# A change to a kernel

A Trainium2 kernel in raw Bass. Each change is traced through the code before it is run; then its result is given, and at the end why.

## The inputs

From the reference program:

~~~python
kernel_name = 'mk_flamingo_gated_d1_seqx_r4_c4e83a'
~~~

The reference program's inputs, by name, type and shape:

~~~text
x: float32 [8, 512, 256]
ctx_1024: float32 [8, 512, 256]
g_xattn: float32 [1]
g_ffn: float32 [1]
L0_xattn_Wq: float32 [256, 256]
L0_xattn_Wk: float32 [256, 256]
L0_xattn_Wv: float32 [256, 256]
L0_xattn_Wo: float32 [256, 256]
L0_ffn_Wg: float32 [256, 8]
L0_ffn_bg: float32 [8]
L0_ffn_W1: float32 [8, 256, 256]
L0_ffn_b1: float32 [8, 256]
L0_ffn_W2: float32 [8, 256, 256]
L0_ffn_b2: float32 [8, 256]
~~~

## The kernel

This version passes the check below. Parts that the changes do not touch are left out, as marked.

~~~python
from contextlib import ExitStack
import concourse.bass as bass
from concourse import mybir
ALU = mybir.AluOpType
ACT = mybir.ActivationFunctionType
AX = mybir.AxisListType
F32 = mybir.dt.float32
BF16 = mybir.dt.bfloat16
I32 = mybir.dt.int32
U32 = mybir.dt.uint32
P = 128
D = 256
KC = D // P
H = 16
EPS = 1e-5
GB = 4
# ... lines 17 to 22 stand in the diff
C_TOK = C_TRI8 + 64
C_NUM = C_TOK + 32
C_BLK = C_NUM + E * 32
C_END = C_BLK + 4
def wait(eng, sem, value):
    if isinstance(value, int) and value <= 0:
        return
    eng.wait_ge(sem, value)
# ... lines 31 to 35 left out
class Steps:
    def __init__(self, eng, sem, call, per_call):
        self.eng, self.sem, self.base, self.per, self.at = eng, sem, call * per_call, per_call, 0
    def then(self, ins, passed=None):
        ins.then_inc(self.sem, 1)
        self.at += 1
        assert self.at <= self.per
        if passed is None:
# ... lines 44 to 50 stand in the diff
    region = P + tokens
    blocks = tiles + E - 1
    x_v = x.rearrange("(p j) d -> p j d", p=P)
    rows = nc.dram_tensor("routed_rows", (E * region, ROW), F32).ap()
    with ExitStack() as stack:
        def sb(name, shape, dt=F32):
            return stack.enter_context(nc.sbuf_tensor("sb_" + name, shape, dt))
        def ps(name, shape):
            return stack.enter_context(nc.psum_tensor("ps_" + name, shape, F32))
# ... lines 60 to 68 stand in the diff
        b2_sb = sb("b2", [P, E, D])
        gates = sb("gates", [P, 2])
        tg = sb("tg", [P, 2])
        tri = sb("tri", [P, P], BF16)
        ones = sb("ones", [P, P], BF16)
        neg_half = sb("neg_half", [P, 2])
        x_sb = sb("x", [P, tiles, D])
        ct = sb("ct", [P, KC, 2, P])
        st = sb("st", [P, 2, 6])
# ... lines 78 to 85 stand in the diff
        qt = sb("qt", [P, 32, H])
        kt = sb("kt", [P, 32, H])
        vt = sb("vt", [P, 32, H])
# ... lines 89 to 95 left out
        at = sb("at", [P, 2, GB, 4, H])
        om = sb("om", [P, 2, H, 32])
        cn = sb("cn", [P, 2, H, H])
        ot = sb("ot", [P, KC, 2, P])
# ... lines 100 to 106 stand in the diff
        lw = sb("lw", [P, 2])
        oh = sb("oh", [P, 2, E])
        oh_b = sb("oh_b", [P, 2, E], BF16)
        base = sb("base", [P, E])
        rb = sb("rb", [P, 2, E])
        tot = sb("tot", [P, 2, E])
# ... lines 113 to 126 left out
        lap_d = sb("lap_d", [P, 2, 32], BF16)
        skip = sb("skip", [P, 64])
# ... lines 129 to 134 left out
        xbt = [sb(f"xbt_{i}", [P, KC, P]) for i in range(2)]
        ht = [sb(f"ht_{i}", [P, KC, P]) for i in range(2)]
        yo = [sb(f"yo_{i}", [P, D]) for i in range(2)]
# ... lines 138 to 154 stand in the diff
        qt_out, kt_out, vt_out = sem("qt_out"), sem("kt_out"), sem("vt_out")
        kb_done, vb_done = sem("kb_done"), sem("vb_done")
        score_done = sem("score_done")
        max_done, sub_done, exp_done = sem("max_done"), sem("sub_done"), sem("exp_done")
        at_done, at_out = sem("at_done"), sem("at_out")
        sum_done, inv_done, rt_done = sem("sum_done"), sem("inv_done"), sem("rt_done")
        av_done = sem("av_done")
# ... lines 162 to 168 stand in the diff
        pad_in = sem("pad_in")
        tab_step, tab_done = sem("tab_step"), sem("tab_done")
# ... lines 171 to 177 left out
        ident = cst[:, C_ID:C_ID + P]
        block = stack.enter_context(nc.Block())
        def slots(eng, pre, slot):
            pre()
            slot(0)
            slot(1)
            with eng.Fori(2, pairs - 1) as k:
                slot(k)
            slot(pairs - 1)
            slot(pairs)
            slot(pairs + 1)
        def has(k, shift):
            return not isinstance(k, int) or 0 <= k + shift < pairs
# ... lines 191 to 198 left out
        def fetch_w1(eng, b, q):
            ex = eng.value_load(tab[0:1, 1, bass.ds(b, 1)], min_val=0, max_val=E - 1)
            wait(eng, gelu_done, b - RING + 1)
# ... lines 202 to 219 stand in the diff
            def load(n):
                if has(n, 1):
                    load_x(n + 1)
# ... lines 223 to 229 stand in the diff
            sp.wait_ge(consts_ok, 1)
            sp.dma_start(rows.rearrange("(e r) w -> r e w", e=E)[0:P],
                         pad_row[:].unsqueeze(1).broadcast_to([P, E, ROW])).then_inc(pad_in, 16)
            sp.dma_start(w2_sb[:], w2).then_inc(late_in, 16)
            sp.dma_start(b2_sb[:].rearrange("p e d -> p (e d)"), b2.partition_broadcast(P)).then_inc(late_in, 16)
# ... lines 235 to 237 left out
            sp.wait_ge(tab_done, 1)
            sp.wait_ge(routed, 32 * pairs)
            sp.wait_ge(pad_in, 16)
            def fetch(b, q, turn):
                row = sp.value_load(tab[0:1, 0, bass.ds(b, 1)], min_val=0, max_val=(E - 1) * region + tokens)
                wait(sp, yf_done, b - RING + 1)
                sp.dma_start(xb[q][:], rows[bass.ds(row, P), :]).then_inc(xb_in[q], 16)
                if not isinstance(b, int) or b >= RING:
                    fetch_w1(sp, b, q)
            block_slots(sp, fetch, 0)
            for i in range(2):
# ... lines 249 to 281 stand in the diff
                                        y[:, T8 * g:T8 * (g + 1), :].rearrange("p t h -> p (t h)"), ident)
# ... lines 283 to 289 stand in the diff
                wait(pe, vt_out, n)
                wait(pe, ot_out, n - 1)
                transpose_y(y_v, 1, vt_done)
            def transpose_q(n):
                pe.wait_ge(yq_out, n + 1)
                pe.wait_ge(kt_out, n + 1)
                wait(pe, at_out, 2 * n - 1)
                transpose_y(y_q, 0, qt_done)
# ... lines 298 to 310 stand in the diff
            def transpose_a(n, more):
                for s in range(2):
# ... lines 313 to 317 left out
                    for g in range(GB):
                        last = pe.transpose(tr[s][:, g * P:(g + 1) * P],
                                            pe_x[:, s, g * P:(g + 1) * P], ident)
# ... lines 321 to 339 stand in the diff
                        last = pe.transpose(tr[1][:, q:q + P],
                                            cn[:, s, 8 * kc:8 * kc + 8, :].rearrange("p h i -> p (h i)"), ident)
                last.then_inc(ot_done, 1)
            def project_o(n, more):
# ... lines 344 to 387 stand in the diff
                    project_v(k + 1)
                    transpose_k(k + 1)
                    project_q(k + 1)
                    transpose_v(k + 1)
                if has(k, -1):
                    project_o(k - 1, more)
                if has(k, 0):
# ... lines 395 to 427 stand in the diff
                wait(pe, xbt_out, b - 1)
                for kc in range(KC):
                    last = pe.transpose(tr[i][:, kc * P:(kc + 1) * P], xbn[i][:, kc * P:(kc + 1) * P], ident)
                last.then_inc(xbt_done, 1)
            def layer1(b, q, turn):
                i = q % 2
                pe.wait_ge(xbt_out, b + 1)
                pe.wait_ge(w1_in[q], 16 * (turn + 1))
# ... lines 436 to 442 stand in the diff
            def layer2(b, i):
                ex = pe.value_load(tab[0:1, 1, bass.ds(b, 1)], min_val=0, max_val=E - 1)
# ... lines 445 to 458 stand in the diff
            def expert_slot(b, q, turn):
                i = q % 2
                known = isinstance(b, int)
# ... lines 462 to 466 left out
                    transpose_b(b + 2, i)
# ... lines 468 to 477 stand in the diff
                act.copy(qt[:].rearrange("p a b -> p (a b)"), tr[0][:]).then_inc(qt_out, 1)
            def copy_kt(n):
                act.wait_ge(kt_done, n + 1)
                wait(act, kb_done, 2 * n)
                act.copy(kt[:].rearrange("p a b -> p (a b)"), tr[0][:]).then_inc(kt_out, 1)
            def copy_vt(n):
                act.wait_ge(vt_done, n + 1)
                wait(act, vb_done, n)
                act.copy(vt[:].rearrange("p a b -> p (a b)"), tr[1][:]).then_inc(vt_out, 1)
# ... lines 487 to 490 left out
            def spread_k(n, first, end):
                if first == T_DVE:
                    wait(act, score_done, 2 * n)
                    act.wait_ge(kt_out, n + 1)
                last = spread(kb, kt, first, end)
                if end == T8:
                    last.then_inc(kb_done, 1)
            def spread_v(n):
                wait(act, av_done, 2 * n)
                act.wait_ge(vt_out, n + 1)
                spread(vb, vt, 0, T8).then_inc(vb_done, 1)
            def exps(n, s):
                act.wait_ge(sub_done, 2 * n + s + 1)
                act.activation(pe_x[:, s, :], pe_x[:, s, :], ACT.Exp, scale=float(H) ** -0.5).then_inc(exp_done, 1)
            def copy_at(n, s):
                act.wait_ge(at_done, 2 * n + s + 1)
                wait(act, av_done, 2 * n)
                act.copy(at[:, s].rearrange("p g c i -> p (g c) i"),
                         tr[s][:].rearrange("p (q w) -> p q w", w=32)[:, :, 0:H]).then_inc(at_out, 1)
            def copy_ot(n):
# ... lines 511 to 527 stand in the diff
                if has(k, 0):
# ... lines 529 to 537 stand in the diff
                if more:
# ... lines 539 to 553 stand in the diff
                i = q % 2
                known = isinstance(b, int)
                if not known or b < blocks:
# ... lines 557 to 563 stand in the diff
                    copy_xbt(b + 2, i)
                if known and b + 3 < RING:
                    fetch_w1(act, b + 3, b + 3)
            def copy_xbt(b, i):
                act.wait_ge(xbt_done, b + 1)
                wait(act, h_done, b - 1)
                act.copy(xbt[i][:].rearrange("p a b -> p (a b)"), tr[i][:, 0:KC * P]).then_inc(xbt_out, 1)
# ... lines 571 to 577 left out
        def _(dve):
# ... lines 579 to 584 stand in the diff
                for s in range(2):
# ... lines 586 to 608 stand in the diff
                for t in range(T_DVE):
                    last = dve.tensor_scalar(kb[:, :, t, :], kt[:], cst[:, C_MASK + t:C_MASK + t + 1], None, ALU.mult)
# ... lines 611 to 617 stand in the diff
                dve.tensor_tensor(pe_x[:, s, :].rearrange("p (t j) -> p t j", j=H), sv,
                                  mx[:, s, :].unsqueeze(2).broadcast_to([P, 32, H]), ALU.subtract).then_inc(sub_done, 1)
            def sums(n, s):
                dve.wait_ge(exp_done, 2 * n + s + 1)
                dve.tensor_reduce(sm[:, s, :], pe_x[:, s, :].rearrange("p (t j) -> p t j", j=H), AX.X, ALU.add).then_inc(sum_done, 1)
            def invert(n):
                dve.wait_ge(sum_done, 2 * n + 2)
                dve.reciprocal(rs[:], sm[:]).then_inc(inv_done, 1)
# ... lines 626 to 643 stand in the diff
                for s in range(2):
                    last = dve.bn_aggr(xs[:, s, D:D + 2], st1[:, s, :])
                step.then(last)
                dve.tensor_scalar(ve1[:], xs[:, :, D + 1], EPS, None, ALU.add).then_inc(res_var, 1)
                dve.tensor_copy(xs[:, :, D + 2], cst[:, bass.ds(C_TOK + 2 * n, 2)])
            def wide(ap):
                return ap.unsqueeze(1).broadcast_to([P, 2, E])
            def deep(ap):
# ... lines 652 to 661 stand in the diff
                for s in range(2):
                    last = dve.scalar_tensor_tensor(le[:, s, :], lg[:, s, :], lm[:, s:s + 1], cst[:, C_REV:C_REV + E],
                                                    ALU.is_equal, ALU.mult)
                step.then(last)
                step.then(dve.tensor_reduce(lw[:], le[:], AX.X, ALU.max))
                wait(dve, rank_done, n)
                dve.tensor_tensor(oh[:], le[:], deep(lw[:]), ALU.is_equal)
# ... lines 669 to 676 stand in the diff
                dve.wait_ge(rank_read, n + 1)
                dve.tensor_tensor(rb[:, 1, :], rb[:, 1, :], tot[:, 0, :], ALU.add)
                step.then(dve.tensor_tensor(base[:], base[:], tot[:, 0, :], ALU.add))
                dve.tensor_tensor(rb[:], rb[:], oh[:], ALU.mult)
                step.then(dve.tensor_tensor(base[:], base[:], tot[:, 1, :], ALU.add))
                step.then(dve.tensor_reduce(pos[:], rb[:], AX.X, ALU.add))
# ... lines 683 to 688 stand in the diff
                    read_ranks(k - 2)
# ... lines 690 to 719 stand in the diff
                dve.memset(ones[:], 1.0)
                dve.memset(mean_w[:], 1.0 / D)
# ... lines 722 to 755 stand in the diff
            step.then(dve.tensor_reduce(nb[:], nbm[:], AX.X, ALU.add))
            dve.scalar_tensor_tensor(org[:], nb[:], float(P), cst[:, C_BASE:C_BASE + E], ALU.mult, ALU.add)
# ... lines 758 to 761 left out
            def block_number(half, times_p):
                at_c = C_BLK + 2 * half + times_p
                return cst[:, at_c:at_c + 1]
# ... lines 765 to 785 left out
            step.then(dve.tensor_reduce(lap[:], past[:], AX.X, ALU.add))
            for half in range(2):
# ... lines 788 to 794 stand in the diff
                wait(dve, xbt_done, b - 1)
                dve.tensor_scalar(xbn[i][:], xb[q][:, 0:D], xb[q][:, D:D + 1], xb[q][:, D + 1:D + 2],
                                  ALU.subtract, ALU.mult).then_inc(xbn_done, 1)
            def finish(b, q, nth):
                i = q % 2
# ... lines 800 to 806 stand in the diff
                dve.scalar_tensor_tensor(yf[i][:], yo[i][:], tg[:, 1:2], xb[q][:, 0:D], ALU.mult, ALU.add).then_inc(yf_done, 1)
# ... lines 808 to 817 left out
        @block.gpsimd
# ... lines 819 to 824 stand in the diff
                pool.tensor_tensor(xs[:, :, D + 1], ve1[:], neg_half[:], ALU.pow).then_inc(res_pow, 1)
            def divide(n):
                pool.wait_ge(rt_done, n + 1)
                pool.wait_ge(om_done, 2 * n + 2)
# ... lines 829 to 833 left out
            def route(n):
                pool.wait_ge(pos_done, n + 1)
                wait_apart(pool, res_pow, n + 1, passed_pool)
                for s in range(2):
                    pool.indirect_dma_start(rows, bass.IndirectOffsetOnAxis(ap=pos_i[:, s:s + 1], axis=0),
                                            xs[:, s, :], None).then_inc(routed, 16)
# ... lines 840 to 860 stand in the diff
                pool.indirect_dma_start(out, bass.IndirectOffsetOnAxis(ap=tok_i[i][:, 0:1], axis=0),
                                        yf[i][:], None, bounds_check=tokens - 1, oob_is_err=False).then_inc(stored[i], 16)
            block_slots(pool, store, 0)
def kernel(x, ctx_1024, g_xattn, g_ffn, L0_xattn_Wq, L0_xattn_Wk, L0_xattn_Wv, L0_xattn_Wo, L0_ffn_Wg,
# ... lines 865 to 872 left out
    tokens = shape[0] * shape[1]
    tiles = tokens // P
    pairs = tiles // 2
    region = P + tokens
# ... lines 877 to 883 stand in the diff
    w2 = chunked(a["L0_ffn_W2"]).transpose(1, 0, 2, 3)
    p = np.arange(P)
    consts = np.zeros((P, C_END), np.float32)
# ... lines 887 to 891 left out
    consts[:, C_TRI8:C_TRI8 + E * E] = (np.arange(E)[None, :] <= np.arange(E)[:, None]).reshape(-1)
    consts[:, C_TOK:C_TOK + tiles] = tiles * p[:, None] + np.arange(tiles)[None, :]
# ... lines 894 to 901 stand in the diff
    nc = bacc.Bacc("TRN2", target_bir_lowering=False, num_devices=1)
# ... lines 903 to 907 left out
~~~

## The check

Each version is built for the chip and then run in the instruction-level simulator with its race detector on. The run must end, and the outputs must be finite and agree with the reference within bounds. A version can fail by a data race, a semaphore race, a deadlock, NaN or inf, wrong values, a read of memory that it has not written, or a refusal by the build. The simulator fills memory that was never written with NaN and refuses most reads of bytes that still belong to an earlier tile. The race detector takes semaphore waits and drains, with what follows from them, as order. Queue order serves between TensorE's matmuls and transposes, except in the row-tile case below; on another engine it does not order a compute instruction's write after an earlier compute instruction's read, whatever the distance. It also counts as data races, when nothing orders them, two engines on one PSUM bank and 32-partition quadrant, reads included; two matmuls from different row tiles of one tiling mode into one bank and quadrant; and two Pool instructions in which different Q7 cores both read or both write the same 16 partitions, the cores being counted from each operand's start partition. A wait on an engine's compute instruction covers its earlier compute instructions. Most reads of SBUF or PSUM bytes last written under another tensor's name are refused, padding included.

## Change 1, to the kernel above

~~~diff
--- before.py
+++ after.py
@@ -17,6 +17,7 @@
 T8 = 8
 T_DVE = 2
 E = 8
+DE = D + E
 RING = 8
 ROW = D + 4
 C_ID, C_TRI, C_MASK, C_REV, C_BASE, C_TRI8 = 0, P, 2 * P, 2 * P + 8, 2 * P + 16, 2 * P + 24
@@ -44,7 +45,7 @@
             self.eng.wait_ge(self.sem, self.base + self.at)
         else:
             wait_apart(self.eng, self.sem, self.base + self.at, passed)
-def flamingo_block(nc, x, ctx_t, g_x, g_f, w_qkvo, wg, bg, w1b, w2, b2, consts, out):
+def flamingo_block(nc, x, x_t, ctx_t, g_x, g_f, w_kv, w_qg, w_o, wo_t, bg, w1b, w2, b2, consts, out):
     tokens = x.shape[0]
     tiles = tokens // P
     pairs = tiles // 2
@@ -60,9 +61,11 @@
         def sem(name):
             return stack.enter_context(nc.semaphore(name))
         cst = sb("cst", [P, C_END])
-        wt = sb("wt", [P, 4, KC, D])
-        wg_sb = sb("wg", [P, KC, E])
-        wg_c = sb("wg_c", [P, KC, E])
+        wkv = sb("wkv", [P, 2, KC, D])
+        wqg = sb("wqg", [P, KC, DE])
+        wqg_c = sb("wqg_c", [P, KC, DE])
+        wo_sb = sb("wo", [P, KC, D])
+        wog = sb("wog", [P, KC, DE])
         mean_w = sb("mean_w", [P, P])
         bg_sb = sb("bg", [P, E])
         w2_sb = sb("w2", [P, E, KC, D])
@@ -78,8 +81,9 @@
         mv = sb("mv", [P, 2, 2])
         ve = sb("ve", [P, 2])
         rstd = sb("rstd", [P, 2])
-        xn = sb("xn", [P, 2, D])
         xt = sb("xt", [P, KC, 2, P])
+        q_n = sb("q_n", [P, 2, D])
+        xg = sb("xg", [P, pairs, 2, E])
         y_q = sb("y_q", [P, 32, H])
         y_k = sb("y_k", [P, 32, H])
         y_v = sb("y_v", [P, 32, H])
@@ -100,7 +104,6 @@
         xs = sb("xs", [P, 2, ROW])
         st1 = sb("st1", [P, 2, 6])
         ve1 = sb("ve1", [P, 2])
-        x1t = sb("x1t", [P, KC, 2, P])
         lg = sb("lg", [P, 2, E])
         lm = sb("lm", [P, 2])
         le = sb("le", [P, 2, E])
@@ -138,17 +141,19 @@
         yf = [sb(f"yf_{i}", [P, D]) for i in range(2)]
         tok_i = [sb(f"tok_i_{i}", [P, 1], U32) for i in range(2)]
         tr = [ps(f"tr{i}", [P, 512]) for i in range(2)]
-        pr = [ps(f"pr{i}", [P, 512]) for i in range(2)]
-        s_ps = ps("s", [P, 1024])
-        o_ps = ps("o", [P, 1024])
+        pr = ps("pr", [P, 1024])
+        so = ps("so", [P, 1024])
+        qg = ps("qg", [P, 1024])
+        rank_ps = qg[:, DE:DE + 4 * E]
+        wog_ps = qg[:, DE + 4 * E:DE + 6 * E]
         cst_in, gate_in, late_in = sem("cst_in"), sem("gate_in"), sem("late_in")
-        wq_in, wk_in, wv_in, wo_in = sem("wq_in"), sem("wk_in"), sem("wv_in"), sem("wo_in")
-        x_in, ct_in = sem("x_in"), sem("ct_in")
+        wk_in, wv_in, wq_in, wo_in = sem("wk_in"), sem("wv_in"), sem("wq_in"), sem("wo_in")
+        x_in, xt_in, ct_in = sem("x_in"), sem("xt_in"), sem("ct_in")
         setup_step, consts_ok, zero_ok = sem("setup_step"), sem("consts_ok"), sem("zero_ok")
-        tanh_ok, wg_mean, wg_ok = sem("tanh_ok"), sem("wg_mean"), sem("wg_ok")
+        tanh_ok, mean_done, wqg_ok = sem("tanh_ok"), sem("mean_done"), sem("wqg_ok")
+        wog_done, wog_ok = sem("wog_done"), sem("wog_ok")
         passed_dve, passed_pool = sem("passed_dve"), sem("passed_pool")
-        ln_step, ln_var, ln_pow, ln_done = sem("ln_step"), sem("ln_var"), sem("ln_pow"), sem("ln_done")
-        xt_done, xt_out = sem("xt_done"), sem("xt_out")
+        ln_step, ln_var, ln_pow, qn_done = sem("ln_step"), sem("ln_var"), sem("ln_pow"), sem("qn_done")
         q_done, k_done, v_done = sem("q_done"), sem("k_done"), sem("v_done")
         yq_out, yk_out, yv_out = sem("yq_out"), sem("yk_out"), sem("yv_out")
         qt_done, kt_done, vt_done = sem("qt_done"), sem("kt_done"), sem("vt_done")
@@ -162,7 +167,6 @@
         om_done = sem("om_done")
         cn_done, ot_done, ot_out, wo_done = sem("cn_done"), sem("ot_done"), sem("ot_out"), sem("wo_done")
         res_step, res_var, res_pow = sem("res_step"), sem("res_var"), sem("res_pow")
-        x1t_done, x1t_out, lg_done = sem("x1t_done"), sem("x1t_out"), sem("lg_done")
         pick_step, oh_done, rank_done = sem("pick_step"), sem("oh_done"), sem("rank_done")
         pos_step, rank_read, pos_done = sem("pos_step"), sem("rank_read"), sem("pos_done")
         routed = sem("routed")
@@ -202,18 +206,6 @@
             eng.dma_start(w1_sb[q][:], w1b[bass.ds(ex, 1)].rearrange("a p f -> p (a f)")).then_inc(w1_in[q], 16)
         @block.sync
         def _(sp):
-            def pre():
-                sp.dma_start(ct[:].rearrange("p a b c -> p (a b c)"), ctx_t[0]).then_inc(ct_in, 16)
-                sp.dma_start(wt[:, 1], w_qkvo[:, 1]).then_inc(wk_in, 16)
-                sp.dma_start(x_sb[:, 0:2, :], x_v[:, 0:2, :]).then_inc(x_in, 16)
-                sp.dma_start(wt[:, 2], w_qkvo[:, 2]).then_inc(wv_in, 16)
-                sp.dma_start(cst[:], consts).then_inc(cst_in, 16)
-                sp.dma_start(wt[:, 0], w_qkvo[:, 0]).then_inc(wq_in, 16)
-                sp.dma_start(gates[:, 0:1], g_x.partition_broadcast(P)).then_inc(gate_in, 16)
-                sp.dma_start(gates[:, 1:2], g_f.partition_broadcast(P)).then_inc(gate_in, 16)
-                sp.dma_start(wg_sb[:], wg).then_inc(gate_in, 16)
-                sp.dma_start(bg_sb[:], bg.partition_broadcast(P)).then_inc(gate_in, 16)
-                sp.dma_start(wt[:, 3], w_qkvo[:, 3]).then_inc(wo_in, 16)
             def load_x(n):
                 sp.wait_ge(x_in, 16 * n)
                 sp.dma_start(x_sb[:, bass.ds(2 * n, 2), :], x_v[:, bass.ds(2 * n, 2), :]).then_inc(x_in, 16)
@@ -223,7 +215,21 @@
                 sp.wait_ge(v_done, n)
                 sp.dma_start(ct[:].rearrange("p a b c -> p (a b c)"),
                              ctx_t[bass.ds(n, 1)].rearrange("a p f -> p (a f)")).then_inc(ct_in, 16)
-            pre()
+                sp.wait_ge(q_done, n)
+                sp.dma_start(xt[:].rearrange("p a b c -> p (a b c)"),
+                             x_t[bass.ds(n, 1)].rearrange("a p f -> p (a f)")).then_inc(xt_in, 16)
+            sp.dma_start(ct[:].rearrange("p a b c -> p (a b c)"), ctx_t[0]).then_inc(ct_in, 16)
+            sp.dma_start(wkv[:, 0], w_kv[:, 0]).then_inc(wk_in, 16)
+            sp.dma_start(wkv[:, 1], w_kv[:, 1]).then_inc(wv_in, 16)
+            sp.dma_start(wqg[:], w_qg).then_inc(wq_in, 16)
+            sp.dma_start(cst[:], consts).then_inc(cst_in, 16)
+            sp.dma_start(x_sb[:, 0:2, :], x_v[:, 0:2, :]).then_inc(x_in, 16)
+            sp.dma_start(xt[:].rearrange("p a b c -> p (a b c)"), x_t[0]).then_inc(xt_in, 16)
+            sp.dma_start(gates[:, 0:1], g_x.partition_broadcast(P)).then_inc(gate_in, 16)
+            sp.dma_start(gates[:, 1:2], g_f.partition_broadcast(P)).then_inc(gate_in, 16)
+            sp.dma_start(bg_sb[:], bg.partition_broadcast(P)).then_inc(gate_in, 16)
+            sp.dma_start(wo_sb[:], w_o).then_inc(wo_in, 16)
+            sp.dma_start(wog[:, :, 0:D], wo_t).then_inc(wo_in, 16)
             load_x(1)
             load(1)
             load(2)
@@ -249,33 +255,31 @@
                 sp.wait_ge(stored[i], 16 * ((blocks + 1 - i) // 2))
         @block.tensor
         def _(pe):
-            def transpose_x(n):
-                pe.wait_ge(ln_done, n + 1)
-                wait(pe, qt_out, n)
-                for kc in range(KC):
-                    for s in range(2):
-                        q = (kc * 2 + s) * P
-                        last = pe.transpose(tr[0][:, q:q + P], xn[:, s, kc * P:(kc + 1) * P], ident)
-                last.then_inc(xt_done, 1)
-            def project(src, w, bank, done):
+            def project(src, w, dst, width, done):
                 for s in range(2):
                     for kc in range(KC):
-                        last = pe.matmul(pr[bank][:, s * D:(s + 1) * D], lhsT=src[:, kc, s, :],
-                                         rhs=wt[:, w, kc, :], start=(kc == 0), stop=(kc == KC - 1))
+                        last = pe.matmul(dst[:, s * 512:s * 512 + width] if width > D else dst[:, s * D:(s + 1) * D],
+                                         lhsT=src[:, kc, s, :], rhs=w[:, kc, :],
+                                         start=(kc == 0), stop=(kc == KC - 1))
                 last.then_inc(done, 1)
+            def pr_read(n, out_sem):
+                if isinstance(n, int) and n < 3:
+                    wait(pe, out_sem, n)
+                else:
+                    pe.wait_ge(res_step, 3 * (n - 3) + 1)
             def project_k(n):
                 pe.wait_ge(ct_in, 16 * (n + 1))
+                pr_read(n, yk_out)
+                project(ct, wkv[:, 0], pr[:, 512:1024], D, k_done)
+            def project_v(n):
+                pr_read(n, yv_out)
+                project(ct, wkv[:, 1], pr[:, 0:512], D, v_done)
+            def project_q(n):
+                pe.wait_ge(xt_in, 16 * (n + 1))
+                wait(pe, qn_done, n)
                 wait(pe, yq_out, n)
-                wait(pe, oh_done, n - 2)
-                project(ct, 1, 1, k_done)
-            def project_v(n):
-                wait(pe, yv_out, n)
                 wait(pe, rank_read, n - 2)
-                project(ct, 2, 0, v_done)
-            def project_q(n):
-                pe.wait_ge(xt_out, n + 1)
-                pe.wait_ge(yk_out, n + 1)
-                project(xt, 0, 1, q_done)
+                project(xt, wqg_c, qg, DE, q_done)
             def transpose_y(y, bank, done):
                 for g in range(GB):
                     last = pe.transpose(tr[bank][:, g * P:(g + 1) * P],
@@ -283,7 +287,7 @@
                 last.then_inc(done, 1)
             def transpose_k(n):
                 pe.wait_ge(yk_out, n + 1)
-                pe.wait_ge(xt_out, n + 1)
+                wait(pe, qt_out, n)
                 transpose_y(y_k, 0, kt_done)
             def transpose_v(n):
                 pe.wait_ge(yv_out, n + 1)
@@ -298,13 +302,15 @@
             def scores(n):
                 pe.wait_ge(qt_out, n + 1)
                 pe.wait_ge(kb_done, 2 * n + 2)
-                wait(pe, sub_done, 2 * n)
+                if isinstance(n, int) and n == 0:
+                    pe.wait_ge(zero_ok, 1)
+                wait(pe, om_done, 2 * n)
                 for s in range(2):
                     for g in range(GB):
                         for c in range(4):
                             i = (g * 4 + c) * 2 + s
                             q = s * 512 + g * P
-                            last = pe.matmul(s_ps[32 * c:32 * c + H, q:q + P], lhsT=qt[:, i, :],
+                            last = pe.matmul(so[32 * c:32 * c + H, q:q + P], lhsT=qt[:, i, :],
                                              rhs=kb[:, i, :, :].rearrange("p t j -> p (t j)"),
                                              start=True, stop=True)
                     last.then_inc(score_done, 1)
@@ -321,19 +327,17 @@
                     last.then_inc(at_done, 1)
             def values(n, s):
                 pe.wait_ge(vb_done, n + 1)
-                wait(pe, om_done, 2 * n)
                 pe.wait_ge(at_out, 2 * n + s + 1)
                 for g in range(GB):
                     for c in range(4):
                         i = (g * 4 + c) * 2 + s
                         q = s * 512 + g * P
-                        last = pe.matmul(o_ps[32 * c:32 * c + H, q:q + P], lhsT=at[:, s, g, c, :],
+                        last = pe.matmul(so[32 * c:32 * c + H, q:q + P], lhsT=at[:, s, g, c, :],
                                          rhs=vb[:, i, :, :].rearrange("p t h -> p (t h)"),
                                          start=True, stop=True)
                 last.then_inc(av_done, 1)
             def transpose_o(n):
                 pe.wait_ge(cn_done, n + 1)
-                wait(pe, x1t_out, n)
                 for kc in range(KC):
                     for s in range(2):
                         q = (kc * 2 + s) * P
@@ -344,44 +348,24 @@
                 pe.wait_ge(ot_out, n + 1)
                 if more:
                     pe.wait_ge(yv_out, n + 3)
-                wait(pe, rank_read, n)
-                project(ot, 3, 0, wo_done)
-            def transpose_x1(n, halves):
-                pe.wait_ge(res_step, 3 * n + 1)
-                pe.wait_ge(at_out, halves)
-                for kc in range(KC):
-                    for s in range(2):
-                        q = (kc * 2 + s) * P
-                        last = pe.transpose(tr[1][:, q:q + P], xs[:, s, kc * P:(kc + 1) * P], ident)
-                last.then_inc(x1t_done, 1)
-            def logits(n, more):
-                pe.wait_ge(x1t_out, n + 1)
-                if more:
-                    pe.wait_ge(yq_out, n + 3)
-                wait(pe, oh_done, n)
-                for s in range(2):
-                    for kc in range(KC):
-                        last = pe.matmul(pr[1][:, s * E:(s + 1) * E], lhsT=x1t[:, kc, s, :],
-                                         rhs=wg_c[:, kc, :], start=(kc == 0), stop=(kc == KC - 1))
-                last.then_inc(lg_done, 1)
+                    pe.wait_ge(yk_out, n + 3)
+                project(ot, wog, pr, DE, wo_done)
             def ranks(n):
                 pe.wait_ge(oh_done, n + 1)
                 rhs = oh_b[:].rearrange("p s e -> p (s e)")
-                pe.matmul(pr[0][:, 0:2 * E], lhsT=tri[:], rhs=rhs, start=True, stop=True)
-                pe.matmul(pr[0][:, 2 * E:4 * E], lhsT=ones[:], rhs=rhs, start=True, stop=True).then_inc(rank_done, 1)
+                pe.matmul(rank_ps[:, 0:2 * E], lhsT=tri[:], rhs=rhs, start=True, stop=True)
+                pe.matmul(rank_ps[:, 2 * E:4 * E], lhsT=ones[:], rhs=rhs, start=True, stop=True).then_inc(rank_done, 1)
             def slot(k):
                 more = has(k, 1)
-                first = isinstance(k, int) and k == 0
                 if isinstance(k, int) and k == 1:
                     pe.wait_ge(consts_ok, 1)
-                    pe.wait_ge(wo_in, 16)
+                    pe.wait_ge(wog_ok, 1)
+                if more:
+                    project_k(k + 1)
                 if has(k, 0):
                     scores(k)
                 if has(k, -2):
                     ranks(k - 2)
-                if more:
-                    transpose_x(k + 1)
-                    project_k(k + 1)
                 if has(k, -1):
                     transpose_o(k - 1)
                 if more:
@@ -395,33 +379,31 @@
                     transpose_a(k, more)
                 if more:
                     transpose_q(k + 1)
-                if first:
-                    pe.wait_ge(wg_ok, 1)
                 if has(k, 0):
                     values(k, 0)
-                if has(k, -1):
-                    transpose_x1(k - 1, 2 * k + 2 if has(k, 0) else 2 * pairs)
-                if has(k, 0):
                     values(k, 1)
-                if has(k, -1):
-                    logits(k - 1, more)
             def pre():
                 pe.wait_ge(wk_in, 16)
                 project_k(0)
+                pe.wait_ge(wq_in, 16)
+                pe.wait_ge(zero_ok, 1)
+                for kc in range(KC):
+                    last = pe.matmul(qg[:, 0:DE], lhsT=mean_w[:], rhs=wqg[:, kc, :], start=(kc == 0), stop=(kc == KC - 1))
+                last.then_inc(mean_done, 1)
                 pe.wait_ge(wv_in, 16)
                 project_v(0)
                 pe.wait_ge(cst_in, 16)
-                transpose_x(0)
                 transpose_k(0)
-                pe.wait_ge(wq_in, 16)
+                pe.wait_ge(wqg_ok, 1)
                 project_q(0)
                 transpose_v(0)
+                pe.wait_ge(wo_in, 32)
+                for hc in range(KC):
+                    for kc in range(KC):
+                        last = pe.matmul(wog_ps[:, hc * E:(hc + 1) * E], lhsT=wo_sb[:, kc, hc * P:(hc + 1) * P],
+                                         rhs=wqg_c[:, kc, D:DE], start=(kc == 0), stop=(kc == KC - 1))
+                last.then_inc(wog_done, 1)
                 transpose_q(0)
-                pe.wait_ge(gate_in, 64)
-                pe.wait_ge(zero_ok, 1)
-                for kc in range(KC):
-                    last = pe.matmul(o_ps[:, 0:E], lhsT=mean_w[:], rhs=wg_sb[:, kc, :], start=(kc == 0), stop=(kc == KC - 1))
-                last.then_inc(wg_mean, 1)
             slots(pe, pre, slot)
             def transpose_b(b, i):
                 pe.wait_ge(xbn_done, b + 1)
@@ -436,7 +418,7 @@
                 wait(pe, gelu_done, b - 1)
                 for ic in range(KC):
                     for kc in range(KC):
-                        last = pe.matmul(pr[i][:, ic * P:(ic + 1) * P],
+                        last = pe.matmul(pr[:, 512 * i + ic * P:512 * i + (ic + 1) * P],
                                          lhsT=w1_sb[q][:, kc * D + ic * P:kc * D + (ic + 1) * P],
                                          rhs=xbt[i][:, kc, :], start=(kc == 0), stop=(kc == KC - 1))
                 last.then_inc(h_done, 1)
@@ -445,14 +427,14 @@
                 pe.wait_ge(gelu_done, b + 1)
                 wait(pe, yb_done, b - 1)
                 for ic in range(KC):
-                    last = pe.matmul(o_ps[:, 512 * i:512 * i + D], lhsT=ht[i][:, ic, :],
+                    last = pe.matmul(so[:, 512 * i:512 * i + D], lhsT=ht[i][:, ic, :],
                                      rhs=w2_sb[:, bass.ds(ex, 1), ic, :].rearrange("p a d -> p (a d)"),
                                      start=(ic == 0), stop=(ic == KC - 1))
                 last.then_inc(y_done, 1)
             pe.wait_ge(late_in, 32)
             pe.wait_ge(tab_done, 1)
             pe.wait_ge(lap_done, 1)
-            pe.matmul(s_ps[:, 0:64], lhsT=ones[:], rhs=lap_d[:].rearrange("p a b -> p (a b)"),
+            pe.matmul(qg[:, 0:64], lhsT=ones[:], rhs=lap_d[:].rearrange("p a b -> p (a b)"),
                       start=True, stop=True).then_inc(lap_spread, 1)
             transpose_b(0, 0)
             transpose_b(1, 1)
@@ -468,10 +450,13 @@
             block_slots(pe, expert_slot, 1)
         @block.scalar
         def _(act):
-            def copy_xt(n):
-                act.wait_ge(xt_done, n + 1)
-                wait(act, q_done, n)
-                act.copy(xt[:].rearrange("p a b c -> p (a b c)"), tr[0][:]).then_inc(xt_out, 1)
+            def scale_q(n):
+                act.wait_ge(q_done, n + 1)
+                act.wait_ge(ln_pow, n + 1)
+                wait(act, yq_out, n)
+                for s in range(2):
+                    last = act.activation(q_n[:, s, :], qg[:, 512 * s:512 * s + D], ACT.Copy, scale=rstd[:, s:s + 1])
+                last.then_inc(qn_done, 1)
             def copy_qt(n):
                 act.wait_ge(qt_done, n + 1)
                 wait(act, score_done, 2 * n)
@@ -511,17 +496,10 @@
                 act.wait_ge(ot_done, n + 1)
                 wait(act, wo_done, n)
                 act.copy(ot[:].rearrange("p a b c -> p (a b c)"), tr[1][:]).then_inc(ot_out, 1)
-            def copy_x1t(n):
-                act.wait_ge(x1t_done, n + 1)
-                wait(act, lg_done, n)
-                act.copy(x1t[:].rearrange("p a b c -> p (a b c)"), tr[1][:]).then_inc(x1t_out, 1)
             def slot(k):
                 more = has(k, 1)
                 if has(k, 0):
                     spread_v(k)
-                if more:
-                    copy_xt(k + 1)
-                if has(k, 0):
                     exps(k, 0)
                 if has(k, -1):
                     copy_ot(k - 1)
@@ -529,9 +507,10 @@
                     exps(k, 1)
                 if more:
                     copy_kt(k + 1)
-                    spread_k(k + 1, T_DVE, 5)
+                    spread_k(k + 1, T_DVE, 4)
+                    scale_q(k + 1)
                     copy_vt(k + 1)
-                    spread_k(k + 1, 5, 6)
+                    spread_k(k + 1, 4, 6)
                 if has(k, 0):
                     copy_at(k, 0)
                     copy_at(k, 1)
@@ -539,15 +518,14 @@
                     spread_k(k + 1, 6, 7)
                     copy_qt(k + 1)
                     spread_k(k + 1, 7, T8)
-                if has(k, -1):
-                    copy_x1t(k - 1)
             def pre():
-                copy_xt(0)
                 copy_kt(0)
-                spread_k(0, T_DVE, T8)
+                spread_k(0, T_DVE, 5)
+                scale_q(0)
+                spread_k(0, 5, T8)
+                copy_vt(0)
                 copy_qt(0)
-                copy_vt(0)
-                act.wait_ge(gate_in, 64)
+                act.wait_ge(gate_in, 48)
                 act.activation(tg[:], gates[:], ACT.Tanh).then_inc(tanh_ok, 1)
             slots(act, pre, slot)
             def expert_slot(b, q, turn):
@@ -557,7 +535,7 @@
                     act.wait_ge(h_done, b + 1)
                     wait(act, y_done, b - 1)
                     for ic in range(KC):
-                        last = act.activation(ht[i][:, ic, :], pr[i][:, ic * P:(ic + 1) * P], ACT.Gelu,
+                        last = act.activation(ht[i][:, ic, :], pr[:, 512 * i + ic * P:512 * i + (ic + 1) * P], ACT.Gelu,
                                               bias=w1_sb[q][:, KC * D + ic:KC * D + ic + 1])
                     last.then_inc(gelu_done, 1)
                 if not known or b + 2 < blocks:
@@ -579,6 +557,7 @@
             def stats_x(n):
                 step = Steps(dve, ln_step, n, 2)
                 dve.wait_ge(x_in, 16 * (n + 1))
+                wait(dve, ln_pow, n)
                 for s in range(2):
                     last = dve.bn_stats(st[:, s, :], x_sb[:, bass.ds(2 * n + s, 1), :].rearrange("p a d -> p (a d)"))
                 step.then(last, passed_dve)
@@ -586,23 +565,24 @@
                     last = dve.bn_aggr(mv[:, s, :], st[:, s, :])
                 step.then(last)
                 dve.tensor_scalar(ve[:], mv[:, :, 1], EPS, None, ALU.add).then_inc(ln_var, 1)
-            def norm_x(n):
-                dve.wait_ge(ln_pow, n + 1)
-                wait(dve, xt_done, n)
-                for s in range(2):
-                    last = dve.tensor_scalar(xn[:, s, :], x_sb[:, bass.ds(2 * n + s, 1), :].rearrange("p a d -> p (a d)"),
-                                             mv[:, s, 0:1], rstd[:, s:s + 1], ALU.subtract, ALU.mult)
-                last.then_inc(ln_done, 1)
-            def turn_qk(n, done, done_t, y, bank, out_sem):
-                dve.wait_ge(done, n + 1)
-                wait(dve, done_t, n)
-                dve.transpose(y[:].rearrange("p t h -> p h t"),
-                              pr[bank][:].rearrange("p (s h i) -> p h s i", s=2, h=H)).then_inc(out_sem, 1)
+            def turn_k(n):
+                dve.wait_ge(k_done, n + 1)
+                wait(dve, kt_done, n)
+                dve.transpose(y_k[:].rearrange("p t h -> p h t"),
+                              pr[:, 512:1024].rearrange("p (s h i) -> p h s i", s=2, h=H)).then_inc(yk_out, 1)
             def turn_v(n):
                 dve.wait_ge(v_done, n + 1)
                 wait(dve, vt_done, n)
                 dve.transpose(y_v[:].rearrange("p t j -> p j t"),
-                              pr[0][:].rearrange("p (s h j) -> p j s h", s=2, h=H)).then_inc(yv_out, 1)
+                              pr[:, 0:512].rearrange("p (s h j) -> p j s h", s=2, h=H)).then_inc(yv_out, 1)
+            def turn_q(n):
+                dve.wait_ge(q_done, n + 1)
+                dve.tensor_copy(xg[:, bass.ds(n, 1)].rearrange("p a s e -> p (a s) e"),
+                                qg[:].rearrange("p (s c) -> p s c", s=2)[:, :, D:DE])
+                dve.wait_ge(qn_done, n + 1)
+                wait(dve, qt_done, n)
+                dve.transpose(y_q[:].rearrange("p t h -> p h t"),
+                              q_n[:].rearrange("p s (h i) -> p h s i", h=H)).then_inc(yq_out, 1)
             def spread_k(n):
                 dve.wait_ge(kt_out, n + 1)
                 wait(dve, score_done, 2 * n)
@@ -611,7 +591,7 @@
                 last.then_inc(kb_done, 1)
             def shift(n, s):
                 dve.wait_ge(score_done, 2 * n + s + 1)
-                sv = s_ps[:, 512 * s:512 * (s + 1)].rearrange("p (t j) -> p t j", j=H)
+                sv = so[:, 512 * s:512 * (s + 1)].rearrange("p (t j) -> p t j", j=H)
                 dve.tensor_reduce(mx[:, s, :], sv, AX.X, ALU.max).then_inc(max_done, 1)
                 wait(dve, at_done, 2 * n)
                 dve.wait_ge(max_done, 2 * n + s + 1)
@@ -626,18 +606,19 @@
                 dve.wait_ge(inv_done, n + 1)
                 wait(dve, cn_done, n)
                 dve.transpose(rt[:].rearrange("p s t -> p (s t)"), rs[:].rearrange("p s t -> p (s t)")).then_inc(rt_done, 1)
-            def turn_o(n):
+            def turn_o(n, s):
                 wait(dve, cn_done, n)
-                for s in range(2):
-                    dve.wait_ge(av_done, 2 * n + s + 1)
-                    dve.transpose(om[:, s], o_ps[:, 512 * s:512 * (s + 1)].rearrange("p (t h) -> p h t", h=H)).then_inc(om_done, 1)
+                dve.wait_ge(av_done, 2 * n + s + 1)
+                dve.transpose(om[:, s], so[:, 512 * s:512 * (s + 1)].rearrange("p (t h) -> p h t", h=H)).then_inc(om_done, 1)
             def residual(n):
                 step = Steps(dve, res_step, n, 3)
                 dve.wait_ge(wo_done, n + 1)
                 wait(dve, routed, 32 * n)
-                wait(dve, x1t_done, n)
-                step.then(dve.scalar_tensor_tensor(xs[:, :, 0:D], pr[0][:].rearrange("p (s d) -> p s d", s=2), tg[:, 0:1],
-                                                   x_sb[:, bass.ds(2 * n, 2), :], ALU.mult, ALU.add))
+                pr_s = pr[:].rearrange("p (s c) -> p s c", s=2)
+                dve.scalar_tensor_tensor(xs[:, :, 0:D], pr_s[:, :, 0:D], tg[:, 0:1],
+                                         x_sb[:, bass.ds(2 * n, 2), :], ALU.mult, ALU.add)
+                step.then(dve.scalar_tensor_tensor(lg[:], pr_s[:, :, D:DE], tg[:, 0:1],
+                                                   xg[:, bass.ds(n, 1)].rearrange("p a s e -> p (a s) e"), ALU.mult, ALU.add))
                 for s in range(2):
                     last = dve.bn_stats(st1[:, s, :], xs[:, s, 0:D])
                 step.then(last, passed_dve)
@@ -652,10 +633,9 @@
                 return ap.unsqueeze(2).broadcast_to([P, 2, E])
             def pick(n):
                 step = Steps(dve, pick_step, n, 4)
-                dve.wait_ge(lg_done, n + 1)
                 dve.wait_ge(res_pow, n + 1)
                 for s in range(2):
-                    last = dve.scalar_tensor_tensor(lg[:, s, :], pr[1][:, s * E:(s + 1) * E], xs[:, s, D + 1:D + 2],
+                    last = dve.scalar_tensor_tensor(lg[:, s, :], lg[:, s, :], xs[:, s, D + 1:D + 2],
                                                     bg_sb[:], ALU.mult, ALU.add)
                 step.then(last)
                 step.then(dve.tensor_reduce(lm[:], lg[:], AX.X, ALU.max))
@@ -669,8 +649,8 @@
                 dve.tensor_tensor(oh_b[:], le[:], deep(lw[:]), ALU.is_equal).then_inc(oh_done, 1)
             def read_ranks(n):
                 dve.wait_ge(rank_done, n + 1)
-                dve.tensor_copy(tot[:].rearrange("p s e -> p (s e)"), pr[0][:, 2 * E:4 * E])
-                dve.tensor_tensor(rb[:], pr[0][:, 0:2 * E].rearrange("p (s e) -> p s e", s=2), wide(base[:]),
+                dve.tensor_copy(tot[:].rearrange("p s e -> p (s e)"), rank_ps[:, 2 * E:4 * E])
+                dve.tensor_tensor(rb[:], rank_ps[:, 0:2 * E].rearrange("p (s e) -> p s e", s=2), wide(base[:]),
                                   ALU.add).then_inc(rank_read, 1)
             def place(n):
                 step = Steps(dve, pos_step, n, 3)
@@ -683,6 +663,9 @@
                 dve.tensor_copy(pos_i[:], pos[:]).then_inc(pos_done, 1)
             def slot(k):
                 more = has(k, 1)
+                if more:
+                    stats_x(k + 1)
+                    turn_k(k + 1)
                 if has(k, 0):
                     shift(k, 0)
                 if has(k, -2):
@@ -690,30 +673,25 @@
                 if has(k, 0):
                     shift(k, 1)
                 if more:
-                    turn_qk(k + 1, k_done, kt_done, y_k, 1, yk_out)
-                if has(k, 2):
-                    stats_x(k + 2)
+                    turn_v(k + 1)
                 if has(k, 0):
                     sums(k, 0)
-                if more:
-                    turn_v(k + 1)
                 if has(k, -2):
                     place(k - 2)
                 if has(k, 0):
                     sums(k, 1)
                     invert(k)
                 if more:
-                    turn_qk(k + 1, q_done, qt_done, y_q, 1, yq_out)
-                if has(k, 2):
-                    norm_x(k + 2)
-                if more:
+                    turn_q(k + 1)
                     spread_k(k + 1)
                 if has(k, -1):
                     residual(k - 1)
                 if has(k, 0):
-                    turn_o(k)
+                    turn_o(k, 0)
                 if has(k, -1):
                     pick(k - 1)
+                if has(k, 0):
+                    turn_o(k, 1)
             def pre():
                 step = Steps(dve, setup_step, 0, 3)
                 dve.memset(neg_half[:], -0.5)
@@ -722,34 +700,28 @@
                 dve.memset(xs[:], 0.0)
                 dve.memset(tab_f[:], 0.0)
                 dve.memset(pad_row[:], 0.0)
-                dve.memset(s_ps[:], 0.0)
-                step.then(dve.memset(o_ps[:], 0.0))
+                step.then(dve.memset(so[:], 0.0))
                 dve.memset(pad_row[:, D + 2:D + 3], 2.0 * tokens)
                 dve.sem_inc(zero_ok, 1)
+                turn_k(0)
+                dve.wait_ge(wq_in, 16)
+                dve.wait_ge(mean_done, 1)
+                dve.tensor_tensor(wqg_c[:], wqg[:], qg[:, 0:DE].unsqueeze(1).broadcast_to([P, KC, DE]),
+                                  ALU.subtract).then_inc(wqg_ok, 1)
                 stats_x(0)
-                norm_x(0)
-                turn_qk(0, k_done, kt_done, y_k, 1, yk_out)
                 turn_v(0)
                 dve.wait_ge(cst_in, 16)
-                turn_qk(0, q_done, qt_done, y_q, 1, yq_out)
                 spread_k(0)
-                stats_x(1)
-                norm_x(1)
+                turn_q(0)
                 dve.tensor_copy(tri[:], cst[:, C_TRI:C_TRI + P])
                 step.then(dve.tensor_copy(base[:], cst[:, C_BASE:C_BASE + E]))
                 dve.sem_inc(consts_ok, 1)
-                dve.wait_ge(gate_in, 64)
+                dve.wait_ge(wo_in, 32)
+                dve.wait_ge(wog_done, 1)
+                dve.tensor_copy(wog[:, :, D:DE], wog_ps.rearrange("p (c e) -> p c e", c=KC)).then_inc(wog_ok, 1)
+                dve.wait_ge(gate_in, 48)
                 dve.wait_ge(tanh_ok, 1)
-                dve.wait_ge(wg_mean, 1)
-                dve.tensor_tensor(wg_c[:], wg_sb[:], o_ps[:, 0:E].unsqueeze(1).broadcast_to([P, KC, E]),
-                                  ALU.subtract).then_inc(wg_ok, 1)
-            pre()
-            slot(0)
-            slot(1)
-            with dve.Fori(2, pairs - 2) as k:
-                slot(k)
-            for k in range(pairs - 2, pairs + 2):
-                slot(k)
+            slots(dve, pre, slot)
             step = Steps(dve, tab_step, 0, 15)
             step.then(dve.tensor_tensor(nbm[:], base[:].unsqueeze(2).broadcast_to([P, E, 32]),
                                         cst[:, C_NUM:C_NUM + E * 32].rearrange("p (e m) -> p e m", e=E), ALU.is_gt))
@@ -788,7 +760,7 @@
                 last = dve.tensor_scalar(lap_d[:, half], cst[:, C_ID:C_ID + 32], lap[:, half:half + 1], None, ALU.mult)
             last.then_inc(lap_done, 1)
             dve.wait_ge(lap_spread, 1)
-            step.then(dve.tensor_scalar(skip[:], s_ps[:, 0:64], block_number(0, 0), 2.0 * tokens, ALU.is_gt, ALU.mult))
+            step.then(dve.tensor_scalar(skip[:], qg[:, 0:64], block_number(0, 0), 2.0 * tokens, ALU.is_gt, ALU.mult))
             def norm_b(b, q, turn):
                 i = q % 2
                 dve.wait_ge(xb_in[q], 16 * (turn + 1))
@@ -800,7 +772,7 @@
                 ex = dve.value_load(tab[0:1, 1, bass.ds(b, 1)], min_val=0, max_val=E - 1)
                 dve.wait_ge(y_done, b + 1)
                 wait(dve, stored[i], 16 * nth)
-                dve.tensor_tensor(yo[i][:], o_ps[:, 512 * i:512 * i + D],
+                dve.tensor_tensor(yo[i][:], so[:, 512 * i:512 * i + D],
                                   b2_sb[:, bass.ds(ex, 1), :].rearrange("p a d -> p (a d)"), ALU.add).then_inc(yb_done, 1)
                 dve.tensor_tensor(tok_i[i][:], xb[q][:, D + 2:D + 3], skip[:, bass.ds(b, 1)], ALU.add)
                 dve.wait_ge(yb_done, b + 1)
@@ -819,6 +791,7 @@
         def _(pool):
             def pow_x(n):
                 pool.wait_ge(ln_var, n + 1)
+                wait(pool, qn_done, n)
                 pool.tensor_tensor(rstd[:], ve[:], neg_half[:], ALU.pow).then_inc(ln_pow, 1)
             def pow_x1(n):
                 pool.wait_ge(res_var, n + 1)
@@ -840,21 +813,16 @@
             def slot(k):
                 if has(k, -1):
                     divide(k - 1)
-                if has(k, 2):
-                    pow_x(k + 2)
+                if has(k, 1):
+                    pow_x(k + 1)
                 if has(k, -2):
                     route(k - 2)
                 if has(k, -1):
                     pow_x1(k - 1)
-            pool.wait_ge(zero_ok, 1)
-            pow_x(0)
-            pow_x(1)
-            slot(0)
-            slot(1)
-            with pool.Fori(2, pairs - 2) as k:
-                slot(k)
-            for k in range(pairs - 2, pairs + 2):
-                slot(k)
+            def pre():
+                pool.wait_ge(zero_ok, 1)
+                pow_x(0)
+            slots(pool, pre, slot)
             def store(b, q, turn):
                 i = q % 2
                 wait_apart(pool, yf_done, b + 1, passed_pool)
@@ -877,7 +845,9 @@
     def chunked(w):
         return np.moveaxis(w.reshape(w.shape[:-2] + (KC, P, w.shape[-1])), -3, -2)
     ctx_t = a["ctx_1024"].reshape(P, pairs, 2, KC, P).transpose(1, 4, 3, 2, 0).reshape(pairs, P, KC * 2 * P)
-    w_qkvo = np.stack([chunked(a[f"L0_xattn_W{n}"].T) for n in "qkvo"], axis=1)
+    x_t = a["x"].reshape(P, pairs, 2, KC, P).transpose(1, 4, 3, 2, 0).reshape(pairs, P, KC * 2 * P)
+    w_kv = np.stack([chunked(a[f"L0_xattn_W{n}"].T) for n in "kv"], axis=1)
+    w_qg = chunked(np.concatenate([a["L0_xattn_Wq"].T, a["L0_ffn_Wg"]], axis=1))
     w1 = chunked(a["L0_ffn_W1"]).reshape(E, P, KC * D)
     b1 = a["L0_ffn_b1"].reshape(E, KC, P).transpose(0, 2, 1)
     w1b = np.concatenate([w1, b1], axis=2)
@@ -894,8 +864,9 @@
     consts[:, C_NUM:C_NUM + E * 32] = (region * np.arange(E)[:, None] + P + P * np.arange(32)[None, :]).reshape(-1)
     consts[:, C_BLK:C_BLK + 4] = np.stack([p, P * p, p + 32, P * (p + 32)], axis=1)
     ins = {
-        "x_in": a["x"].reshape(tokens, D), "ctx_in": ctx_t, "gx_in": a["g_xattn"], "gf_in": a["g_ffn"],
-        "wqkvo_in": w_qkvo, "wg_in": chunked(a["L0_ffn_Wg"]), "bg_in": a["L0_ffn_bg"], "w1_in_": w1b,
+        "x_in": a["x"].reshape(tokens, D), "xt_in_": x_t, "ctx_in": ctx_t, "gx_in": a["g_xattn"], "gf_in": a["g_ffn"],
+        "wkv_in": w_kv, "wqg_in": w_qg, "wo_in_": chunked(a["L0_xattn_Wo"]),
+        "wot_in": chunked(a["L0_xattn_Wo"].T), "bg_in": a["L0_ffn_bg"], "w1_in_": w1b,
         "w2_in": w2, "b2_in": a["L0_ffn_b2"].reshape(-1), "consts_in": consts,
     }
     ins = {k: np.ascontiguousarray(v) for k, v in ins.items()}
~~~

### Trace

1. Diff in order.
   - `DE = D + E` is 264.
   - New SBUF: `wkv`, `wqg`, `wqg_c`, `wo_sb`, `wog`, `q_n`, `xg`. Removed: `wt`, `wg_sb`, `wg_c`, `xn`, `x1t`.
   - PSUM becomes `tr` ×2, `pr` (2 banks), `so` (2), `qg` (2); `rank_ps` and `wog_ps` are columns 264:296 and 296:312 of `qg`.
   - Semaphores: `xt_in`, `mean_done`, `wqg_ok`, `wog_done`, `wog_ok`, `qn_done` added; `xt_done`, `xt_out`, `x1t_*`, `lg_done`, `ln_done`, `wg_*` removed.
   - SP loads `xt` directly.
   - PE: `project` takes a destination; `pr_read` is new; scores and values share `so`; gate logits ride on `project_q` and `project_o`; `transpose_x`, `transpose_x1` and `logits` are gone.
   - ACT: `scale_q` replaces `copy_xt`; `copy_x1t` is gone.
   - DVE: `turn_k`, `turn_q`, per-half `turn_o`; `residual` also writes `lg`; slot order is changed.
   - Pool: `pow_x` runs one pair ahead. The host builds the new inputs.

2. Space and shapes. PSUM is 2 + 2 + 2 + 2 = 8 banks, which fits. `wog_ps` ends at 312, inside bank 0 of `qg`. `project_q` writes 0:264 and 512:776, one bank per matmul with N = 264. SBUF grows by about 3 KiB net, a small growth.

3. `pr`: can `project_k(n)` overwrite a bank still being read? For k = 2, n = 3, it waits `res_step` >= 1, the `lg` instruction of `residual(0)` in DVE slot 1; the wait covers the `xs` instruction before it and `turn_k(2)`, earlier in that slot. For n < 3 no `project_o` has run, and `out_sem` suffices. `project_o(k-1)` waits `yv_out` and `yk_out` >= k+2, so `turn_v(k+1)` and `turn_k(k+1)` have read. When `more` is false, `ot_out` leads back through `cn_done` and `om_done` to `turn_o(k-1, 1)`, which follows `residual(k-2)`. `pr` is ordered.

4. `so`: values(k, s) waits `at_out` >= 2k+s+1, which comes through `exp_done` from `sub_done` of that half, so the scores have been consumed. scores(k) waits `om_done` >= 2k, both halves of the previous `turn_o`. The bank is handed over both ways.

5. `lg` and `xg`. `residual(n)` overwrites `lg` after `pick(n-1)` read it; the `step.then` in `pick` makes DVE wait on those reads. `xg` is written in `turn_q(n)` and read in `residual(n)`; `wo_done` comes from PE after `transpose_q(n)` waited `yq_out`, whose increment follows the `xg` copy. No hole here.

6. `ranks(k-2)` writes `qg` bank 0. Its `oh_done` >= k-1 comes from `pick(k-2)` in DVE slot k-1, after `turn_q(k)` there, and `turn_q(k)` waited `qn_done`. `project_q(k+1)` waits `rank_read` >= k-1. PE against each reader is ordered in the steady state.

7. The two readers of `qg`: is DVE kept apart from ACT? ACT:
   `act.wait_ge(q_done, n + 1)`, `act.wait_ge(ln_pow, n + 1)`, `wait(act, yq_out, n)`, then activations over `qg[:, 512 * s:512 * s + D]`, then `qn_done`.
   DVE:
   `dve.wait_ge(q_done, n + 1)`, then `dve.tensor_copy(xg..., qg[:].rearrange(...)[:, :, D:DE])`, and only afterwards `dve.wait_ge(qn_done, n + 1)`.
   Both are released by the same `q_done`. The copy touches 256:264 and 768:776, ACT touches 0:256 and 512:768: the same two banks, all four quadrants. The Trainium skill's PSUM page says two engines on one bank and quadrant collide even when both read and the columns differ.

8. Could another chain order them? Take n = 0.
   - ACT's earlier waits reach `copy_kt(0)`, `spread_k`, and `ln_pow` >= 1, which comes from `stats_x(0)` on DVE, before `turn_q(0)`. `yq_out` >= 0 is skipped. Nothing on ACT waits for the `xg` copy.
   - DVE before its copy waits `kt_out` >= 1 (in `spread_k(0)`) and `q_done` >= 1; `kt_out` is incremented by `copy_kt(0)`, before `scale_q(0)` on ACT.
   For a middle trip, k = 5, n = 6: ACT needs `yq_out` >= 6, the previous pair's turn; DVE has waited `exp_done` >= 12, from `exps(5, 1)`, ahead of `scale_q(6)` in ACT order. The last trip, n = pairs-1, has the same form. Neither direction is ordered: a PSUM bank conflict in every pair.

9. `wog_ps` in the PE prelude. After `project_q(0)` and `transpose_v(0)`, PE waits only `wo_in` >= 32 and then writes `qg[:, 296:312]`, bank 0. `transpose_v(0)` waits `yv_out` >= 1; on DVE `turn_v(0)` precedes `turn_q(0)`. `transpose_q(0)`, which waits `yq_out`, comes after these matmuls. So they are unordered with `scale_q(0)` reading bank 0 on ACT and with the `xg` copy on DVE. This is a second conflict.

10. Deadlock. In the prelude: `zero_ok`, the mean matmul, `mean_done`, `wqg_ok`, `project_q(0)`, `q_done`; `ln_pow` from `stats_x(0)` through Pool; `scale_q(0)`, `qn_done`, `turn_q(0)`, `yq_out`, `transpose_q(0)`. No cycle. In slot k, `pow_x(k+1)` needs `stats_x(k+1)`, first on DVE, and `qn_done` of the previous slot; `pick(k-1)` needs `pow_x1(k-1)`, which needs `residual(k-1)`, earlier on DVE. This advances.

11. Values and operands. `mean_w` holds 1/D, so the mean matmul gives column means and `wqg_c` is centred; q = rstd·(x·Wc) equals the normalised projection, and the logits add x·Wg_c to the gated Wo·Wg_c term. ACT and DVE may read PSUM, and each new DVE instruction has at most one PSUM tensor input. `gate_in` is now 48 for three loads. `xt` is reloaded only after `q_done`.

12. Weighing. Steps 7 and 8 give two engines on the same banks with no order, independent of timing and met in the prelude; step 9 adds a PE write into the same bank. Build, deadlock and values show no fault ahead of them. The forecast is that the race detector reports a data race on `qg`.

Verdict before the run: it fails with a data race (chance of passing: 5 in 100).

### Result

The version failed with a data race.

~~~text
PsumBankConflict: PSUM bank conflict (core 0): DVE READ(ps_qg) and the earlier PE WRITE(ps_qg) both use PSUM bank 6, partitions 0-31, and nothing orders them: the earlier instruction is PE instruction #26 and engine DVE is only synchronized with PE instructions through #18.
Prior Instruction I-837 :  PE Matmult out=[dt.float32@ps_qg_set+304:[[1024, 128], [1, 8]]] in=[dt.float32@sb_wqg_c_set+520:[[528, 128], [1, 8]], dt.float32@sb_wo_set+384:[[512, 128], [1, 128]]] start_tensor_calc=False stop_tensor_calc=True tile_size=(128, 128) tile_position=(0, 0)  update:S[wog_done]++1
Current Instruction I-2819 : DVE TensorCopy wait:S[q_done]>=1 out=[dt.float32@sb_xg_set:[[256, 128], [1, 16]]] in=[dt.float32@ps_qg_set+256:[[1024, 128], [512, 2], [1, 8]]] 
~~~

## Trying a fix

Step 9: PE #26 is the last `wog_ps` matmul (offset 304), while DVE, past `q_done`, knows PE through #18, the end of `project_q(0)`. Steps 7 and 8 found the ACT-DVE clash. PE must await `yq_out`, and the `xg` copy `qn_done`.

~~~diff
--- before.py
+++ after.py
@@ -399,4 +399,5 @@
                 transpose_v(0)
                 pe.wait_ge(wo_in, 32)
+                pe.wait_ge(yq_out, 1)
                 for hc in range(KC):
                     for kc in range(KC):
@@ -578,7 +579,7 @@
             def turn_q(n):
                 dve.wait_ge(q_done, n + 1)
+                dve.wait_ge(qn_done, n + 1)
                 dve.tensor_copy(xg[:, bass.ds(n, 1)].rearrange("p a s e -> p (a s) e"),
                                 qg[:].rearrange("p (s c) -> p s c", s=2)[:, :, D:DE])
-                dve.wait_ge(qn_done, n + 1)
                 wait(dve, qt_done, n)
                 dve.transpose(y_q[:].rearrange("p t h -> p h t"),
~~~

`qn_done` puts the `xg` copy behind both ACT reads, and `yq_out` puts the `wog_ps` matmuls behind both engines. `turn_q(0)` needs only `project_q(0)` and `scale_q(0)`, so no cycle arises. `project_q(1)` follows the DVE read of `wog_ps` through `transpose_k(1)` and `yk_out`. The main risk is a second fault around `tr`, whose guards in `transpose_a` are partly left out, or in the reordered slots. A pass is likely. Chance of passing: 82 in 100.

The patched version passed the check.

The run bears out that both waits together leave no reported fault; neither hunk was tested alone, and the patched version was not run on a chip. The patch cures the fault, giving up the overlap of the `wog_ps` matmuls and `xg` copy with `scale_q`. The matmuls could instead follow `transpose_q(0)`. "needs only `project_q(0)` and `scale_q(0)`" leaves out what stands ahead of it on DVE: `turn_v(0)` and `spread_k(0)`, hence `v_done` and `kt_out`. Both come from work ahead of `project_q(0)` on PE or `scale_q(0)` on ACT, so there is still no cycle.

## Why change 1 failed

The deciding rule, that two engines may not be on one bank and quadrant with nothing ordering them, reads included, is in the check's text and in the Trainium skill's PSUM page. Before the change the mean matmul wrote `o_ps`, which only DVE read, and only DVE read the projections in `pr`.

A chip would be harmed when the accesses overlap: the PSUM page reports a hardware error and wrong read data for a TensorE write against a VectorE read.

The trace in hindsight. Step 9 decided it: it named the `wog_ps` matmuls and the `xg` copy, the pair of the message, but called it a second conflict. Step 12 put the `scale_q` read against the `xg` copy of steps 7 and 8 first. That conflict follows from the printed lines, yet the failing run does not name it. The patched version has neither: `turn_q` waits `qn_done` before the copy, and the matmuls wait `yq_out`. The `scale_q(0)` side of step 9 is likewise not named by the run.

To carry over. When a small result is packed into spare columns of a PSUM bank, check that its matmul is ordered with every other engine's reads and writes of that bank and quadrant, and that two readers on different engines released by the same semaphore are ordered with each other there.
